# A change to a kernel

A Trainium2 kernel in Tile for eight cores. Each change is traced through the code before it is run; then its result is given, and at the end why.

## The inputs

From the reference program:

~~~python
kernel_name = 'mk_seq_postln_d1_jaxref_r8_92af12'
~~~

The reference program's inputs, by name, type and shape, before any split over the cores:

~~~text
L0_attn_x: bfloat16 [8, 1024, 128]
L0_attn_gamma: bfloat16 [128]
L0_attn_beta: bfloat16 [128]
L0_attn_f_in_w: bfloat16 [512, 128]
L0_attn_f_conv_w: bfloat16 [256, 1, 4]
L0_attn_f_conv_b: bfloat16 [256]
L0_attn_f_xproj_w: bfloat16 [40, 256]
L0_attn_f_dt_w: bfloat16 [256, 8]
L0_attn_f_dt_b: bfloat16 [256]
L0_attn_f_A_log: bfloat16 [256, 16]
L0_attn_f_D: bfloat16 [256]
L0_attn_f_out_w: bfloat16 [128, 256]
L0_attn_b_in_w: bfloat16 [512, 128]
L0_attn_b_conv_w: bfloat16 [256, 1, 4]
L0_attn_b_conv_b: bfloat16 [256]
L0_attn_b_xproj_w: bfloat16 [40, 256]
L0_attn_b_dt_w: bfloat16 [256, 8]
L0_attn_b_dt_b: bfloat16 [256]
L0_attn_b_A_log: bfloat16 [256, 16]
L0_attn_b_D: bfloat16 [256]
L0_attn_b_out_w: bfloat16 [128, 256]
L0_ffn_Wg: bfloat16 [128, 8]
L0_ffn_bg: bfloat16 [8]
L0_ffn_W0: bfloat16 [8, 128, 512]
L0_ffn_b0: bfloat16 [8, 512]
L0_ffn_W1: bfloat16 [8, 128, 512]
L0_ffn_b1: bfloat16 [8, 512]
L0_ffn_W2: bfloat16 [8, 512, 128]
L0_ffn_b2: bfloat16 [8, 128]
~~~

## The kernel

This version passes the check below. Lines that stand in the diff are not repeated here, as marked.

~~~python
import concourse.bass as bass
import concourse.tile as tile
from concourse import mybir
F32 = mybir.dt.float32
FR = mybir.dt.float32r
BF = mybir.dt.bfloat16
HF = mybir.dt.float16
ACT = mybir.ActivationFunctionType
ALU = mybir.AluOpType
AX = mybir.AxisListType
EPS = 1e-5
T = 1024
K = 512
def input_shard_spec():
    return {"L0_attn_x": (("core_a", "core_b", "hbm"), None, None)}
def kernel(tc, ins, outs):
    nc = tc.nc
    out = outs[0]
    x = ins["L0_attn_x"]
    dirs = ("f", "b")
    def P_(d, name):
        return ins["L0_attn_%s_%s" % (d, name)]
# ... lines 23 to 30 stand in the diff
        nc.sync.dma_start(out=X[0][:], in_=xv[0])
        inw, cw, xpw, dtw, alog, outw, vec, rows = {}, {}, {}, {}, {}, {}, {}, {}
        vlist = {"f": [("gamma", ins["L0_attn_gamma"][:].rearrange("(h p) -> h p", h=1), 1),
                       ("beta", ins["L0_attn_beta"][:].rearrange("(h p) -> h p", h=1), 1)],
                 "b": [("b0", ins["L0_ffn_b0"][:].rearrange("e (c p) -> (e c) p", p=128), 32),
                       ("b1", ins["L0_ffn_b1"][:].rearrange("e (c p) -> (e c) p", p=128), 32)]}
        for d in dirs:
            for nm in ("conv_b", "dt_b", "D"):
                vlist[d].append((d + nm, P_(d, nm)[:].rearrange("(h p) -> h p", h=2), 2))
            NV = sum(n for _, _, n in vlist[d])
            vec[d] = cp.tile([NV, 128], BF, name="vec" + d)
            r0 = 0
            for nm, ap, n in vlist[d]:
                rows[nm] = (d, r0)
                r0 += n
        qs_ = {"f": (nc.scalar, nc.sync), "b": (nc.sync, nc.sync)}
        for d in dirs:
            e0, e1 = qs_[d]
            inw[d] = cp.tile([128, 4, 128], BF, name="inw" + d)
            e0.dma_start(out=inw[d][:], in_=P_(d, "in_w")[:, :].rearrange("(c p) k -> p c k", p=128))
            cw[d] = cp.tile([128, 2, 4], BF, name="cw" + d)
            e1.dma_start(out=cw[d][:], in_=P_(d, "conv_w")[:, 0, :].rearrange("(h p) j -> p h j", p=128))
            for i, (nm, ap, n) in enumerate(vlist[d]):
                r0 = rows[nm][1]
                (e0, e1)[i % 2].dma_start(out=vec[d][r0:r0 + n, :], in_=ap)
            if d == "f":
                nc.sync.dma_start(out=X[1][:], in_=xv[1])
            xpw[d] = cp.tile([40, 256], BF, name="xpw" + d)
            e1.dma_start(out=xpw[d][:], in_=P_(d, "xproj_w")[:, :])
            dtw[d] = cp.tile([128, 2, 8], BF, name="dtw" + d)
            e0.dma_start(out=dtw[d][:], in_=P_(d, "dt_w")[:, :].rearrange("(h p) r -> p h r", p=128))
            alog[d] = cp.tile([128, 2, 16], BF, name="alog" + d)
            e1.dma_start(out=alog[d][:], in_=P_(d, "A_log")[:, :].rearrange("(h p) n -> p h n", p=128))
            outw[d] = cp.tile([128, 256], BF, name="outw" + d)
            e1.dma_start(out=outw[d][:], in_=P_(d, "out_w")[:, :])
        Wg = cp.tile([128, 8], BF, name="Wg")
        nc.sync.dma_start(out=Wg[:], in_=ins["L0_ffn_Wg"][:, :])
        bg = cp.tile([1, 8], BF, name="bg")
        nc.sync.dma_start(out=bg[:], in_=ins["L0_ffn_bg"][:].rearrange("(o e) -> o e", o=1))
        b2 = cp.tile([8, 128], BF, name="b2")
        nc.sync.dma_start(out=b2[:], in_=ins["L0_ffn_b2"][:, :])
        W0 = cp.tile([128, 8, 512], BF, name="W0")
        W1 = cp.tile([128, 8, 512], BF, name="W1")
        W2 = cp.tile([128, 8, 4, 128], BF, name="W2")
        ones = cp.tile([128, 128], BF, name="ones")
        nc.vector.memset(ones[:], 1.0)
        mhalf = cp.tile([128, 8], F32, name="mhalf")
        nc.vector.memset(mhalf[:], -0.5)
        ident = cp.tile([128, 128], BF, name="ident")
        nc.gpsimd.affine_select(out=ident[:], in_=ones[:], pattern=[[-1, 128]], compare_op=ALU.is_equal,
                                fill=0.0, base=0, channel_multiplier=1)
        identr = cp.tile([128, 128], FR, name="identr")
        nc.vector.tensor_copy(out=identr[:], in_=ident[:])
        ident32 = cp.tile([128, 128], F32, name="ident32")
        nc.vector.tensor_copy(out=ident32[:], in_=ident[:])
        xhi = cp.tile([128, T + 6], HF, name="xhi")
        xlo = cp.tile([128, T + 6], HF, name="xlo")
        for t in (xhi, xlo):
            nc.gpsimd.memset(t[:, 0:3], 0.0)
            nc.gpsimd.memset(t[:, T + 3:T + 6], 0.0)
        r = cp.tile([128, 8, 128], F32, name="r")
        vecT, aneg, dgD, outwT, chi, clo, zwT, xpT, dtT, hst = {}, {}, {}, {}, {}, {}, {}, {}, {}, {}
        c_dram = {(d, q): dp.tile([16, K], F32, name="cd%s%d" % (d, q)) for d in dirs for q in range(2)}
        u32, sz, dt, duT, BT = {}, {}, {}, {}, {}
        def col(nm, i=0):
            d, r0 = rows[nm]
            return vecT[d][:, r0 + i:r0 + i + 1]
        scan_ctx = tc.sbuf_pool(name="scan", bufs=2)
        wp = scan_ctx.__enter__()
        def weights(d):
            vps = pp.tile([128, vec[d].shape[0]], BF, name="vps", **MM)
            n = vec[d].shape[0]
            nc.tensor.transpose(vps[:], vec[d][:], ident[0:n, 0:n])
# ... lines 104 to 114 stand in the diff
                nc.tensor.matmul(ps[:], lhsT=inw[d][:, h, :], rhs=dg[:].rearrange("p a b -> p (a b)"), start=True, stop=True)
                nc.scalar.copy(out=chi[d][:, h, :, :].rearrange("p a b -> p (a b)"), in_=ps[:])
                nc.vector.tensor_tensor(out=clo[d][:, h, :, :].rearrange("p a b -> p (a b)"), in0=ps[:],
                                        in1=chi[d][:, h, :, :].rearrange("p a b -> p (a b)"), op=ALU.subtract)
                yield
            tz = pp.tile([128, 2, 128], BF, name="tz", **MM)
# ... lines 121 to 127 stand in the diff
                nc.tensor.transpose(tx[:, h, :], xpw[d][:, h * 128:(h + 1) * 128], ident[0:40, 0:40])
            nc.scalar.copy(out=xpT[d][:, :, 0:8], in_=tx[:, :, 0:8])
# ... lines 130 to 136 stand in the diff
            nc.vector.tensor_copy(out=dtT[d][:], in_=td[:])
            aneg[d] = cp.tile([128, 2, 16], F32, name="aneg" + d)
            nc.scalar.activation(out=aneg[d][:], in_=alog[d][:], func=ACT.Exp)
            nc.vector.tensor_scalar_mul(aneg[d][:], aneg[d][:], -1.0)
            dgD[d] = cp.tile([128, 2, 128], F32, name="dgD" + d)
            for h in range(2):
                nc.vector.tensor_scalar_mul(dgD[d][:, h, :], ident32[:], col(d + "D", h))
            outwT[d] = cp.tile([128, 2, 128], F32, name="owT" + d)
            to = pp.tile([128, 2, 128], BF, name="to", **MM)
            for h in range(2):
                nc.tensor.transpose(to[:, h, :], outw[d][:, h * 128:(h + 1) * 128], ident[:])
            nc.scalar.copy(out=outwT[d][:], in_=to[:])
            hst[d] = cp.tile([128, 16, 2], F32, name="hst" + d)
            yield
        def ln(q):
            st = wp.tile([128, 4, 6], F32, name="st")
            mv = wp.tile([128, 4, 2], F32, name="mv")
            for c in range(4):
                nc.vector.bn_stats(out=st[:, c, :], in_=X[q][:, c, :])
                nc.vector.bn_aggr(out=mv[:, c, :], in_=st[:, c, :])
            rstd = wp.tile([128, 4], F32, name="rstd")
            nc.vector.tensor_scalar_add(rstd[:], mv[:, :, 1], EPS)
            nc.gpsimd.tensor_tensor(out=rstd[:], in0=rstd[:], in1=mhalf[:, 0:4], op=ALU.pow)
            yield
            xh = wp.tile([128, 4, 128], F32, name="xh", bufs=1)
            for c in range(4):
                nc.vector.tensor_scalar(out=xh[:, c, :], in0=X[q][:, c, :], scalar1=mv[:, c, 0:1], scalar2=rstd[:, c:c + 1],
                                        op0=ALU.subtract, op1=ALU.mult)
            tp = pp.tile([128, 4, 128], F32, name="tp", **MM)
            for c in range(4):
                nc.tensor.transpose(tp[:, c, :], xh[:, c, :], ident32[:])
            yield
            sl = slice(3 + q * K, 3 + q * K + K)
            x32 = wp.tile([128, K], F32, name="x32", bufs=1)
            nc.scalar.activation(out=xhi[:, sl].rearrange("k (p c) -> k c p", c=4), in_=tp[:], func=ACT.Identity,
                                 scale=col("gamma"), bias=col("beta"))
            nc.vector.tensor_scalar(out=x32[:].rearrange("k (p c) -> k c p", c=4), in0=tp[:],
                                    scalar1=col("gamma"), scalar2=col("beta"), op0=ALU.mult, op1=ALU.add)
# ... lines 175 to 187 stand in the diff
                pu.append(ps)
                k = 0
                for j in range(4):
                    o = 3 + q * K + (j - 3 if d == "f" else 3 - j)
# ... lines 192 to 218 stand in the diff
                nc.scalar.activation(out=dt[key][:, h, :], in_=ps2[:], func=ACT.Softplus, bias=col(d + "dt_b", h))
            yield
# ... lines 221 to 230 stand in the diff
                for c in range(2):
# ... lines 232 to 242 stand in the diff
        next(l0)
        next(w)
        next(l0)
        next(w)
# ... lines 247 to 258 stand in the diff
            yield 3
            nc.sync.dma_start(out=W1[:], in_=ins["L0_ffn_W1"][:, :, :].rearrange("e p h -> p e h"))
            yield
            nc.sync.dma_start(out=W0[:], in_=ins["L0_ffn_W0"][:, :, :].rearrange("e p h -> p e h"))
# ... lines 263 to 268 stand in the diff
        yps = {}
        mt = {}
        cnt = [0]
        def diag(i):
            ph, np_ = pairs[i]
            key = phases[ph][0:2]
            n = np_ * 2
            Dg = wp.tile([128, 4, 128, 2], FR, name="Dg", bufs=3)
            if i % 5 in (1, 3):
                for j in range(2):
                    nc.gpsimd.affine_select(out=Dg[:, :, :, j], in_=BT[key][:, :, n + j:n + j + 1].to_broadcast([128, 4, 128]),
                                            pattern=[[0, 4], [-1, 128]], compare_op=ALU.is_equal, fill=0.0, base=0, channel_multiplier=1)
            else:
                for c in range(4):
                    for j in range(2):
                        nc.scalar.activation(out=Dg[:, c, :, j], in_=ident[:], func=ACT.Copy, scale=BT[key][:, c, n + j:n + j + 1])
            return Dg
        def qmm(i, h, Dg):
            key = phases[pairs[i][0]][0:2]
            Q = pp.tile([128, K, 2], F32, name="Q%d" % h, tag="Q%d" % h)
            for c in range(4):
                nc.tensor.matmul(Q[:, c * 128:(c + 1) * 128, :].rearrange("p t j -> p (t j)"), lhsT=duT[key][:, c, h * 128:(h + 1) * 128],
                                 rhs=Dg[:, c, :, :].rearrange("p t j -> p (t j)"), start=True, stop=True)
            return Q
        def ymm(i, j):
            ph, np_ = pairs[i]
            key = phases[ph][0:2]
            if np_ == 0 and j == 0:
                yps[ph] = [pp.tile([128, K], F32, name="y%d" % h, tag="y%d" % h) for h in range(2)]
                for h in range(2):
                    nc.tensor.matmul(yps[ph][h][:], lhsT=dgD[key[0]][:, h, :], rhs=u32[key][:, h, :], start=True, stop=False)
# ... lines 300 to 305 stand in the diff
            for h in range(2):
# ... lines 307 to 312 stand in the diff
                for h in range(2):
# ... lines 314 to 327 stand in the diff
            key = phases[ph][0:2]
            Cbs[g] = wp.tile([128, 4, K], F32, name="Cb", bufs=2)
            nc.sync.dma_start(out=Cbs[g][:], in_=c_dram[key][np_ * 2:np_ * 2 + 4, :].unsqueeze(0).to_broadcast([128, 4, K]))
        LAG = 2
        NP = len(pairs)
        gen = background()
        marks = [0]
        quota = 0.0
        def pump(n):
            for _ in range(n):
                v = next(gen, None)
                if v is not None:
                    marks[0] = v
        ms = tc.manual_schedule()
# ... lines 342 to 500 stand in the diff
~~~

## The check

Each version is built for the chip and then run in the instruction-level simulator with its race detector on. The run must end, and the outputs must be finite and agree with the reference within bounds. A version can fail by a data race, a semaphore race, a deadlock, NaN or inf, wrong values, a read of memory that it has not written, or a refusal by the build. The simulator fills memory that was never written with NaN and refuses most reads of bytes that still belong to an earlier tile. Tile gives a tile its slot at its first write; tiles of one tag take their slots in the order in which the code first writes them, while other ready work may be reordered; a deadlock over slots is found when the kernel is built. The race detector takes semaphore waits and drains, with what follows from them, as order. Queue order serves between TensorE's matmuls and transposes, except in the row-tile case below; on another engine it does not order a compute instruction's write after an earlier compute instruction's read, whatever the distance. It also counts as data races, when nothing orders them, two engines on one PSUM bank and 32-partition quadrant, reads included; two matmuls from different row tiles of one tiling mode into one bank and quadrant; and two Pool instructions in which different Q7 cores both read or both write the same 16 partitions, the cores being counted from each operand's start partition. A wait on an engine's compute instruction covers its earlier compute instructions. Most reads of SBUF or PSUM bytes last written under another tensor's name are refused, padding included.

## Change 1, to the kernel above

~~~diff
--- before.py
+++ after.py
@@ -23,8 +23,9 @@
     with (
         tc.sbuf_pool(name="const", bufs=1) as cp,
         tc.tile_pool(name="dram", bufs=1, space=bass.MemoryType.DRAM) as dp,
-        tc.psum_pool(name="ps", bufs=1) as pp,
     ):
+        ps_ctx = tc.psum_pool(name="ps", bufs=1)
+        pp = ps_ctx.__enter__()
         MM = dict(tag="mm", bufs=2)
         X = [cp.tile([128, 4, 128], BF, name="X%d" % q) for q in range(2)]
         xv = x[0].rearrange("(q p c) d -> q p c d", p=128, c=4)
@@ -104,11 +105,11 @@
             vecT[d] = cp.tile([128, n], F32, name="vecT" + d)
             nc.vector.tensor_copy(out=vecT[d][:], in_=vps[:])
             yield
-            chi[d] = wp.tile([128, 2, 4, 128], HF, name="chi", bufs=1)
-            clo[d] = wp.tile([128, 2, 4, 128], BF, name="clo", bufs=1)
-            zwT[d] = wp.tile([128, 2, 128], BF, name="zwT", bufs=1)
-            for h in range(2):
-                dg = wp.tile([128, 4, 128], BF, name="dg")
+            chi[d] = wp.tile([128, 2, 4, 128], HF, name="chi", bufs=2)
+            clo[d] = wp.tile([128, 2, 4, 128], BF, name="clo", bufs=2)
+            zwT[d] = wp.tile([128, 2, 128], BF, name="zwT", bufs=2)
+            for h in range(2):
+                dg = wp.tile([128, 4, 128], BF, name="dg", bufs=1)
                 nc.vector.tensor_tensor(out=dg[:], in0=ident[:].unsqueeze(1).to_broadcast([128, 4, 128]),
                                         in1=cw[d][:, h, :].unsqueeze(2).to_broadcast([128, 4, 128]), op=ALU.mult)
                 ps = pp.tile([128, 512], F32, name="psw", **MM)
@@ -121,7 +122,7 @@
             for h in range(2):
                 nc.tensor.transpose(tz[:, h, :], inw[d][:, 2 + h, :], ident[:])
             nc.scalar.copy(out=zwT[d][:], in_=tz[:])
-            xpT[d] = wp.tile([128, 2, 96], F32, name="xpT", bufs=1)
+            xpT[d] = wp.tile([128, 2, 96], F32, name="xpT", bufs=2)
             nc.gpsimd.memset(xpT[d][:], 0.0)
             tx = pp.tile([128, 2, 40], BF, name="tx", **MM)
             for h in range(2):
@@ -130,7 +131,7 @@
             nc.scalar.copy(out=xpT[d][:, :, 32:96].rearrange("p h (a b) -> p h a b", a=2)[:, :, :, 0:16],
                            in_=tx[:, :, 8:40].rearrange("p h (a b) -> p h a b", a=2))
             yield
-            dtT[d] = wp.tile([8, 2, 128], FR, name="dtT", bufs=1)
+            dtT[d] = wp.tile([8, 2, 128], FR, name="dtT", bufs=2)
             td = pp.tile([8, 2, 128], BF, name="td", **MM)
             for h in range(2):
                 nc.tensor.transpose(td[:, h, :], dtw[d][:, h, :], ident[:])
@@ -175,13 +176,26 @@
             nc.vector.tensor_sub(out=xlo[:, sl], in0=x32[:], in1=xhi[:, sl])
             nc.gpsimd.tensor_scalar_mul(r[:, q * 4:q * 4 + 4, :], X[q][:], 2.0)
             yield
-        def stage(d, q):
+        def stage(d, q, bg=True):
             key = (d, q)
             u32[key] = wp.tile([128, 2, K], F32, name="u32", bufs=3)
             sz[key] = wp.tile([128, 2, K], F32, name="sz", bufs=3)
             dt[key] = wp.tile([128, 2, K], F32, name="dt", bufs=3)
             duT[key] = wp.tile([128, 4, 256], FR, name="duT", bufs=3)
             BT[key] = wp.tile([128, 4, 16], F32, name="BT", bufs=3)
+            def zmm():
+                pz = []
+                for h in range(2):
+                    ps2 = pp.tile([128, 512], F32, name="psz", **MM)
+                    pz.append(ps2)
+                    for k, xt in enumerate((xhi, xlo)):
+                        nc.tensor.matmul(ps2[:], lhsT=zwT[d][:, h, :], rhs=xt[:, 3 + q * K:3 + q * K + K], start=(k == 0), stop=(k == 1))
+                return pz
+            if bg:
+                pz = zmm()
+                for h in range(2):
+                    nc.scalar.copy(out=sz[key][:, h, :], in_=pz[h][:])
+                yield
             pu = []
             for h in range(2):
                 ps = pp.tile([128, 512], F32, name="psu", **MM)
@@ -192,27 +206,30 @@
                     for wt, xt in ((chi, xhi), (chi, xlo), (clo, xhi)):
                         nc.tensor.matmul(ps[:], lhsT=wt[d][:, h, j, :], rhs=xt[:, o:o + K], start=(k == 0), stop=(k == 11))
                         k += 1
-                    if j == 1:
-                        yield
-                yield
+                        if k == 6:
+                            yield
+                if h == 0:
+                    yield
             for h in range(2):
                 nc.scalar.activation(out=u32[key][:, h, :], in_=pu[h][:], func=ACT.Silu, bias=col(d + "conv_b", h))
-            for h in range(2):
-                ps2 = pp.tile([128, 512], F32, name="psz", **MM)
-                for k, xt in enumerate((xhi, xlo)):
-                    nc.tensor.matmul(ps2[:], lhsT=zwT[d][:, h, :], rhs=xt[:, 3 + q * K:3 + q * K + K], start=(k == 0), stop=(k == 1))
-                nc.scalar.activation(out=sz[key][:, h, :], in_=ps2[:], func=ACT.Silu)
+            if bg:
+                nc.scalar.activation(out=sz[key][:], in_=sz[key][:], func=ACT.Silu)
+            else:
+                pz = zmm()
+                for h in range(2):
+                    nc.scalar.activation(out=sz[key][:, h, :], in_=pz[h][:], func=ACT.Silu)
             yield
             ps = pp.tile([96, K], F32, name="psx", **MM)
             for h in range(2):
                 nc.tensor.matmul(ps[:], lhsT=xpT[d][:, h, :], rhs=u32[key][:, h, :], start=(h == 0), stop=(h == 1))
-            xr = wp.tile([8, K], FR, name="xr", bufs=1)
-            nc.vector.tensor_copy(out=xr[:], in_=ps[0:8, :])
-            bc = wp.tile([96, K], F32, name="bc", bufs=1)
+                if h == 0:
+                    yield
+            xr = wp.tile([8, K], FR, name="xr", tag="xh", bufs=1)
+            nc.scalar.copy(out=xr[:], in_=ps[0:8, :])
+            bc = wp.tile([96, K], F32, name="bc", tag="x32", bufs=1)
             nc.scalar.copy(out=bc[:], in_=ps[:])
             nc.sync.dma_start(out=c_dram[key][:], in_=bc[64:80, :])
             yield
-            pd = []
             for h in range(2):
                 ps2 = pp.tile([128, K], F32, name="psd", **MM)
                 nc.tensor.matmul(ps2[:], lhsT=dtT[d][:, h, :], rhs=xr[:], start=True, stop=True)
@@ -221,10 +238,10 @@
             pb = pp.tile([128, 4, 16], F32, name="pb", **MM)
             for c in range(4):
                 nc.tensor.transpose(pb[:, c, :], bc[32:48, c * 128:(c + 1) * 128], ident32[32:48, 32:48])
+            du = wp.tile([128, 2, K], FR, name="du", bufs=1)
+            for h in range(2):
+                nc.vector.tensor_mul(out=du[:, h, :], in0=dt[key][:, h, :], in1=u32[key][:, h, :])
             nc.vector.tensor_copy(out=BT[key][:], in_=pb[:])
-            du = wp.tile([128, 2, K], FR, name="du", bufs=1)
-            for h in range(2):
-                nc.vector.tensor_mul(out=du[:, h, :], in0=dt[key][:, h, :], in1=u32[key][:, h, :])
             yield
             for c2 in range(2):
                 pt = pp.tile([128, 2, 256], F32, name="pt", **MM)
@@ -232,11 +249,88 @@
                     for h in range(2):
                         t0 = (c2 * 2 + c) * 128
                         nc.tensor.matmul(pt[:, c, h * 128:(h + 1) * 128], lhsT=du[:, h, t0:t0 + 128], rhs=identr[:], start=True, stop=True)
-                nc.vector.tensor_copy(out=duT[key][:, c2 * 2:c2 * 2 + 2, :], in_=pt[:])
+                nc.scalar.copy(out=duT[key][:, c2 * 2:c2 * 2 + 2, :], in_=pt[:])
             yield
         def run(g):
             for _ in g:
                 pass
+        def norm(wp, src, dst, n, tag):
+            st = wp.tile([128, n, 6], F32, name="st" + tag)
+            mv = wp.tile([128, n, 2], F32, name="mv" + tag)
+            for c in range(n):
+                nc.vector.bn_stats(out=st[:, c, :], in_=src[:, c, :])
+            for c in range(n):
+                nc.vector.bn_aggr(out=mv[:, c, :], in_=st[:, c, :])
+            rs = wp.tile([128, n], F32, name="rs" + tag)
+            nc.vector.tensor_scalar_add(rs[:], mv[:, :, 1], EPS)
+            nc.gpsimd.tensor_tensor(out=rs[:], in0=rs[:], in1=mhalf[:, 0:n], op=ALU.pow)
+            yield
+            for c in range(n):
+                nc.vector.tensor_scalar(out=dst[:, c, :], in0=src[:, c, :], scalar1=mv[:, c, 0:1], scalar2=rs[:, c:c + 1],
+                                        op0=ALU.subtract, op1=ALU.mult)
+        Wg32 = cp.tile([128, 8], F32, name="Wg32")
+        nc.vector.tensor_copy(out=Wg32[:], in_=Wg[:])
+        bg32 = cp.tile([1, 8], F32, name="bg32")
+        nc.vector.tensor_copy(out=bg32[:], in_=bg[:])
+        one32 = cp.tile([1, 128], F32, name="one32")
+        nc.vector.memset(one32[:], 1.0)
+        xTs, wgts, accs = {}, {}, {}
+        GP = [pp, MM]
+        def gating(th, gp):
+            ps_, MM_ = GP
+            c0 = th * 4
+            x1 = gp.tile([128, 4, 128], F32, name="x1%d" % th)
+            yield from norm(gp, r[:, c0:c0 + 4, :], x1, 4, "a%d" % th)
+            yield
+            tp = ps_.tile([128, 4, 128], F32, name="tp1", **MM_)
+            for c in range(4):
+                nc.tensor.transpose(tp[:, c, :], x1[:, c, :], ident32[:])
+            xT32 = gp.tile([128, 4, 128], F32, name="xT32%d" % th)
+            nc.scalar.copy(out=xT32[:], in_=tp[:])
+            xT = xTs[th] = gp.tile([128, 4, 128], HF, name="xT%d" % th)
+            nc.scalar.copy(out=xT[:], in_=tp[:])
+            yield
+            lg = ps_.tile([128, 4, 8], F32, name="lg", **MM_)
+            for c in range(4):
+                nc.tensor.matmul(lg[:, c, :], lhsT=xT32[:, c, :], rhs=Wg32[:], start=True, stop=False)
+                nc.tensor.matmul(lg[:, c, :], lhsT=one32[:], rhs=bg32[:], start=False, stop=True)
+            ls = gp.tile([128, 4, 8], F32, name="ls%d" % th)
+            nc.scalar.copy(out=ls[:], in_=lg[:])
+            yield
+            mx = gp.tile([128, 4, 8], F32, name="mx%d" % th)
+            rep = gp.tile([128, 4, 8], F32, name="rep%d" % th)
+            for c in range(4):
+                nc.vector.max(out=mx[:, c, :], in_=ls[:, c, :])
+            e1 = gp.tile([128, 4, 8], F32, name="e1%d" % th)
+            nc.vector.tensor_tensor(out=e1[:], in0=ls[:], in1=mx[:, :, 0:1].to_broadcast([128, 4, 8]), op=ALU.subtract)
+            nc.scalar.activation(out=e1[:], in_=e1[:], func=ACT.Exp)
+            nc.vector.memset(mx[:, :, 2:8], 3.0e38)
+            for c in range(4):
+                nc.vector.match_replace(out=rep[:, c, :], in_to_replace=mx[:, c, :], in_values=ls[:, c, :], imm_value=-3.0e38)
+            nc.vector.tensor_tensor(out=rep[:], in0=rep[:], in1=ls[:], op=ALU.not_equal)
+            yield
+            nc.vector.tensor_mul(out=e1[:], in0=e1[:], in1=rep[:])
+            sm = gp.tile([128, 4], F32, name="sm%d" % th)
+            nc.vector.reduce_sum(out=sm[:], in_=e1[:], axis=AX.X)
+            nc.vector.reciprocal(out=sm[:], in_=sm[:])
+            wgt = wgts[th] = gp.tile([128, 4, 8], F32, name="wgt%d" % th)
+            nc.vector.tensor_tensor(out=wgt[:], in0=e1[:], in1=sm[:].unsqueeze(2).to_broadcast([128, 4, 8]), op=ALU.mult)
+            wb = gp.tile([128, 4, 8], BF, name="wb%d" % th)
+            nc.vector.tensor_copy(out=wb[:], in_=wgt[:])
+            yield
+            tw = ps_.tile([8, 4, 128], BF, name="tw", **MM_)
+            for c in range(4):
+                nc.tensor.transpose(tw[:, c, :], wb[:, c, :], ident[:])
+            wT = gp.tile([8, 4, 128], BF, name="wT%d" % th)
+            nc.scalar.copy(out=wT[:], in_=tw[:])
+            yield
+            pb = ps_.tile([128, 4, 128], F32, name="pb", **MM_)
+            for c in range(4):
+                nc.tensor.matmul(pb[:, c, :], lhsT=wT[:, c, :], rhs=b2[:], start=True, stop=True)
+            yield
+            acc = accs[th] = gp.tile([128, 4, 128], F32, name="acc%d" % th)
+            nc.vector.tensor_tensor(out=acc[:], in0=pb[:], in1=x1[:], op=ALU.add)
+            yield
         w = weights("f")
         next(w)
         l0 = ln(0)
@@ -247,12 +341,12 @@
         next(l0)
         run(w)
         run(l0)
-        run(stage("f", 0))
+        run(stage("f", 0, False))
+        run(ln(1))
+        run(weights("b"))
         def background():
-            yield from ln(1)
             yield from stage("f", 1)
             yield 1
-            yield from weights("b")
             yield from stage("b", 1)
             yield 2
             yield from stage("b", 0)
@@ -263,6 +357,10 @@
             yield
             nc.sync.dma_start(out=W2[:], in_=ins["L0_ffn_W2"][:, :, :].rearrange("e (c p) k -> p e c k", p=128))
             yield
+            while 2 not in done:
+                yield
+            yield from gating(1, cp)
+            yield 4
         phases = [("f", 0, True), ("f", 1, False), ("b", 1, True), ("b", 0, False)]
         pairs = [(ph, np_) for ph in range(4) for np_ in range(8)]
         state = {}
@@ -300,6 +398,7 @@
             for h in range(2):
                 nc.tensor.matmul(yps[ph][h][:], lhsT=identr[:], rhs=mt[(i, j)][:, h, :], start=False, stop=(np_ == 7 and j == 1))
         ygs = {}
+        done = set()
         def finish_y(ph):
             key = phases[ph][0:2]
             yg = ygs[ph] = wp.tile([128, 2, K], F32, name="yg", bufs=1)
@@ -307,6 +406,7 @@
                 nc.vector.tensor_tensor(out=yg[:, h, :], in0=yps[ph][h][:], in1=sz[key][:, h, :], op=ALU.mult)
         def finish_o(ph):
             d, q = phases[ph][0:2]
+            done.add(ph)
             po = pp.tile([128, 4, 128], F32, name="po", **MM)
             ygv = ygs[ph][:].rearrange("k h (p c) -> k h c p", c=4)
             for c in range(4):
@@ -314,14 +414,13 @@
                     nc.tensor.matmul(po[:, c, :], lhsT=ygv[:, h, c, :], rhs=outwT[d][:, h, :], start=(h == 0), stop=(h == 1))
             nc.vector.tensor_tensor(out=r[:, q * 4:q * 4 + 4, :], in0=po[:], in1=r[:, q * 4:q * 4 + 4, :], op=ALU.add)
         As = {}
-        def exps(i):
+        def exps(i, h):
             ph, np_ = pairs[i]
             d, q = key = phases[ph][0:2]
-            for h in range(2):
-                for j in range(2):
-                    n = np_ * 2 + j
-                    a = As[(i, h, j)] = wp.tile([128, K], F32, name="a", bufs=8)
-                    nc.scalar.activation(out=a[:], in_=dt[key][:, h, :], func=ACT.Exp, scale=aneg[d][:, h, n:n + 1])
+            for j in range(2):
+                n = np_ * 2 + j
+                a = As[(i, h, j)] = wp.tile([128, K], F32, name="a", bufs=7)
+                nc.scalar.activation(out=a[:], in_=dt[key][:, h, :], func=ACT.Exp, scale=aneg[d][:, h, n:n + 1])
         Cbs = {}
         def cload(g):
             ph, np_ = pairs[g * 2]
@@ -342,159 +441,100 @@
         ms.__enter__()
         cload(0)
         Dgs = {0: diag(0)}
-        exps(0)
+        exps(0, 0)
+        exps(0, 1)
         Dgs[1] = diag(1)
-        rates = [2.3] * 8 + [1.7] * 8 + [1.4] * 16
         for i in range(NP + LAG + 1):
+            if i < NP and i % 2 == 0 and i // 2 + 1 < NP // 2:
+                need = pairs[i + 2][0]
+                while marks[0] < need:
+                    pump(1)
+                cload(i // 2 + 1)
             if i < NP:
                 ph, np_ = pairs[i]
                 d, q, first = phases[ph]
-                if i % 2 == 0 and i // 2 + 1 < NP // 2:
-                    need = pairs[i + 2][0]
-                    while marks[0] < need:
-                        pump(1)
-                    cload(i // 2 + 1)
-                Qs = [qmm(i, 0, Dgs[i]), None]
-            if LAG <= i < NP + LAG:
-                ymm(i - LAG, 0)
-            if i < NP:
-                Qs[1] = qmm(i, 1, Dgs[i])
                 Hs = [wp.tile([128, 2, K], F32, name="H", bufs=4) for j in range(2)]
-                for h in range(2):
+            for h in range(2):
+                if i < NP:
+                    Q = qmm(i, h, Dgs[i])
                     for j in range(2):
                         n = np_ * 2 + j
                         a = As[(i, h, j)]
                         init = 0.0 if first else hst[d][:, n, h:h + 1]
                         H = Hs[j]
                         if d == "f":
-                            nc.vector.tensor_tensor_scan(out=H[:, h, :], data0=a[:], data1=Qs[h][:, :, j], initial=init, op0=ALU.mult, op1=ALU.add)
+                            nc.vector.tensor_tensor_scan(out=H[:, h, :], data0=a[:], data1=Q[:, :, j], initial=init, op0=ALU.mult, op1=ALU.add)
                         else:
-                            nc.vector.tensor_tensor_scan(out=H[:, h, ::-1], data0=a[:, ::-1], data1=Qs[h][:, ::-1, j], initial=init, op0=ALU.mult, op1=ALU.add)
+                            nc.vector.tensor_tensor_scan(out=H[:, h, ::-1], data0=a[:, ::-1], data1=Q[:, ::-1, j], initial=init, op0=ALU.mult, op1=ALU.add)
+                if LAG <= i < NP + LAG:
+                    ymm(i - LAG, h)
                 if i + 1 < NP:
-                    exps(i + 1)
-                if i + 2 < NP:
-                    Dgs[i + 2] = diag(i + 2)
-                for j in range(2):
-                    n = np_ * 2 + j
-                    H = Hs[j]
-                    if first:
-                        e = K - 1 if d == "f" else 0
-                        nc.scalar.copy(out=hst[d][:, n, :], in_=H[:, :, e])
-                    m = wp.tile([128, 2, K], FR, name="m", bufs=5)
-                    eng = nc.vector if cnt[0] % 16 == 15 else nc.gpsimd
-                    cnt[0] += 1
-                    eng.tensor_tensor(out=m[:], in0=H[:], in1=Cbs[i // 2][:, n % 4, :].unsqueeze(1).to_broadcast([128, 2, K]), op=ALU.mult)
-                    mt[(i, j)] = m
-            if LAG <= i < NP + LAG:
-                ymm(i - LAG, 1)
-            if i - LAG - 1 >= 0 and pairs[i - LAG - 1][1] == 7:
-                finish_o(pairs[i - LAG - 1][0])
-            if LAG <= i < NP + LAG and pairs[i - LAG][1] == 7:
-                finish_y(pairs[i - LAG][0])
-            if i < NP:
-                quota += rates[i]
-                pump(int(quota))
-                quota -= int(quota)
+                    exps(i + 1, h)
+                if h == 1:
+                    if i + 2 < NP:
+                        Dgs[i + 2] = diag(i + 2)
+                    if i < NP:
+                        for j in range(2):
+                            n = np_ * 2 + j
+                            H = Hs[j]
+                            if first:
+                                e = K - 1 if d == "f" else 0
+                                nc.scalar.copy(out=hst[d][:, n, :], in_=H[:, :, e])
+                            m = wp.tile([128, 2, K], FR, name="m", bufs=5)
+                            eng = nc.vector if cnt[0] % 16 == 15 else nc.gpsimd
+                            cnt[0] += 1
+                            eng.tensor_tensor(out=m[:], in0=H[:], in1=Cbs[i // 2][:, n % 4, :].unsqueeze(1).to_broadcast([128, 2, K]), op=ALU.mult)
+                            mt[(i, j)] = m
+                    if i - LAG - 1 >= 0 and pairs[i - LAG - 1][1] == 7:
+                        finish_o(pairs[i - LAG - 1][0])
+                    if LAG <= i < NP + LAG and pairs[i - LAG][1] == 7:
+                        finish_y(pairs[i - LAG][0])
+                if i < NP:
+                    pump(1)
+        pump(100)
         ms.__exit__(None, None, None)
         scan_ctx.__exit__(None, None, None)
-        Wg32 = cp.tile([128, 8], F32, name="Wg32")
-        nc.vector.tensor_copy(out=Wg32[:], in_=Wg[:])
-        bg32 = cp.tile([1, 8], F32, name="bg32")
-        nc.vector.tensor_copy(out=bg32[:], in_=bg[:])
-        one32 = cp.tile([1, 128], F32, name="one32")
-        nc.vector.memset(one32[:], 1.0)
-        def norm(wp, src, dst, n, tag):
-            st = wp.tile([128, n, 6], F32, name="st" + tag)
-            mv = wp.tile([128, n, 2], F32, name="mv" + tag)
-            for c in range(n):
-                nc.vector.bn_stats(out=st[:, c, :], in_=src[:, c, :])
-                nc.vector.bn_aggr(out=mv[:, c, :], in_=st[:, c, :])
-            rs = wp.tile([128, n], F32, name="rs" + tag)
-            nc.vector.tensor_scalar_add(rs[:], mv[:, :, 1], EPS)
-            nc.gpsimd.tensor_tensor(out=rs[:], in0=rs[:], in1=mhalf[:, 0:n], op=ALU.pow)
-            for c in range(n):
-                nc.vector.tensor_scalar(out=dst[:, c, :], in0=src[:, c, :], scalar1=mv[:, c, 0:1], scalar2=rs[:, c:c + 1],
-                                        op0=ALU.subtract, op1=ALU.mult)
-        with tc.sbuf_pool(name="moe", bufs=2) as wp:
+        ps_ctx.__exit__(None, None, None)
+        with tc.sbuf_pool(name="moe", bufs=2) as wp, tc.psum_pool(name="ps2", bufs=1) as p2:
+            GP[:] = [p2, dict(tag="pg", bufs=3)]
             every = [wp.tile([128, 8, 4, 128], BF, name="every%d" % th, bufs=1) for th in range(2)]
             mine = [wp.tile([128, 4, 128], BF, name="mine%d" % th, bufs=1) for th in range(2)]
-            xTs, wgts, accs = {}, {}, {}
+            ov = out[:, :, :].rearrange("r (q p c) d -> q p r c d", p=128, c=4)
+            k = 0
             for th in (1, 0):
-                c0 = th * 4
-                x1 = wp.tile([128, 4, 128], F32, name="x1")
-                norm(wp, r[:, c0:c0 + 4, :], x1, 4, "a")
-                tp = pp.tile([128, 4, 128], F32, name="tp1", **MM)
-                for c in range(4):
-                    nc.tensor.transpose(tp[:, c, :], x1[:, c, :], ident32[:])
-                xT32 = wp.tile([128, 4, 128], F32, name="xT32")
-                nc.vector.tensor_copy(out=xT32[:], in_=tp[:])
-                xT = wp.tile([128, 4, 128], HF, name="xT")
-                nc.scalar.copy(out=xT[:], in_=tp[:])
-                xTs[th] = xT
-                lg = pp.tile([128, 4, 8], F32, name="lg", **MM)
-                for c in range(4):
-                    nc.tensor.matmul(lg[:, c, :], lhsT=xT32[:, c, :], rhs=Wg32[:], start=True, stop=False)
-                    nc.tensor.matmul(lg[:, c, :], lhsT=one32[:], rhs=bg32[:], start=False, stop=True)
-                ls = wp.tile([128, 4, 8], F32, name="ls")
-                nc.vector.tensor_copy(out=ls[:], in_=lg[:])
-                mx = wp.tile([128, 4, 8], F32, name="mx")
-                rep = wp.tile([128, 4, 8], F32, name="rep")
-                for c in range(4):
-                    nc.vector.max(out=mx[:, c, :], in_=ls[:, c, :])
-                nc.vector.memset(mx[:, :, 2:8], 3.0e38)
-                for c in range(4):
-                    nc.vector.match_replace(out=rep[:, c, :], in_to_replace=mx[:, c, :], in_values=ls[:, c, :], imm_value=-3.0e38)
-                nc.vector.tensor_tensor(out=rep[:], in0=rep[:], in1=ls[:], op=ALU.not_equal)
-                e1 = wp.tile([128, 4, 8], F32, name="e1")
-                nc.vector.tensor_tensor(out=e1[:], in0=ls[:], in1=mx[:, :, 0:1].to_broadcast([128, 4, 8]), op=ALU.subtract)
-                nc.scalar.activation(out=e1[:], in_=e1[:], func=ACT.Exp)
-                nc.vector.tensor_mul(out=e1[:], in0=e1[:], in1=rep[:])
-                sm = wp.tile([128, 4], F32, name="sm")
-                nc.vector.reduce_sum(out=sm[:], in_=e1[:], axis=AX.X)
-                nc.vector.reciprocal(out=sm[:], in_=sm[:])
-                wgt = wp.tile([128, 4, 8], F32, name="wgt")
-                wgts[th] = wgt
-                nc.vector.tensor_tensor(out=wgt[:], in0=e1[:], in1=sm[:].unsqueeze(2).to_broadcast([128, 4, 8]), op=ALU.mult)
-                wb = wp.tile([128, 4, 8], BF, name="wb")
-                nc.vector.tensor_copy(out=wb[:], in_=wgt[:])
-                tw = pp.tile([8, 4, 128], BF, name="tw", **MM)
-                for c in range(4):
-                    nc.tensor.transpose(tw[:, c, :], wb[:, c, :], ident[:])
-                wT = wp.tile([8, 4, 128], BF, name="wT")
-                nc.vector.tensor_copy(out=wT[:], in_=tw[:])
-                pb = pp.tile([128, 4, 128], F32, name="pb", **MM)
-                for c in range(4):
-                    nc.tensor.matmul(pb[:, c, :], lhsT=wT[:, c, :], rhs=b2[:], start=True, stop=True)
-                acc = wp.tile([128, 4, 128], F32, name="acc")
-                accs[th] = acc
-                nc.vector.tensor_tensor(out=acc[:], in0=pb[:], in1=x1[:], op=ALU.add)
-            for th in (1, 0):
+                if th == 0:
+                    run(gating(0, wp))
                 xr = xTs[th][:].rearrange("p c k -> p (c k)")
                 acc, wgt = accs[th], wgts[th]
                 for e in range(8):
                     hg = wp.tile([128, 4, 512], HF, name="hg", bufs=3)
                     for c in range(4):
-                        pg = pp.tile([128, 512], F32, name="pg", tag="Q%d" % (c % 2))
-                        ph = pp.tile([128, 512], F32, name="ph", **MM)
+                        pg = p2.tile([128, 512], F32, name="pg", tag="pg", bufs=3)
+                        ph = p2.tile([128, 512], F32, name="ph", tag="ph", bufs=3)
                         nc.tensor.matmul(pg[:], lhsT=W1[:, e, c * 128:(c + 1) * 128], rhs=xr, start=True, stop=True)
                         nc.tensor.matmul(ph[:], lhsT=W0[:, e, c * 128:(c + 1) * 128], rhs=xr, start=True, stop=True)
                         sg = wp.tile([128, 512], HF, name="sg", bufs=4)
                         nc.scalar.activation(out=sg[:], in_=pg[:], func=ACT.Silu, bias=col("b1", e * 4 + c))
-                        nc.vector.scalar_tensor_tensor(out=hg[:, c, :], in0=ph[:], scalar=col("b0", e * 4 + c), in1=sg[:],
-                                                       op0=ALU.add, op1=ALU.mult)
-                    py = pp.tile([128, 4, 128], F32, name="py", tag="y%d" % (e % 2))
+                        if k % 3 == 2:
+                            hb = wp.tile([128, 512], HF, name="hb", bufs=3)
+                            nc.scalar.activation(out=hb[:], in_=ph[:], func=ACT.Identity, bias=col("b0", e * 4 + c))
+                            nc.gpsimd.tensor_tensor(out=hg[:, c, :], in0=hb[:], in1=sg[:], op=ALU.mult)
+                        else:
+                            nc.vector.scalar_tensor_tensor(out=hg[:, c, :], in0=ph[:], scalar=col("b0", e * 4 + c), in1=sg[:],
+                                                           op0=ALU.add, op1=ALU.mult)
+                        k += 1
+                    py = p2.tile([128, 4, 128], F32, name="py", tag="py", bufs=2)
                     for t in range(4):
                         for c in range(4):
                             nc.tensor.matmul(py[:, t, :], lhsT=hg[:, c, t * 128:(t + 1) * 128], rhs=W2[:, e, c, :],
                                              start=(c == 0), stop=(c == 3))
-                    for t in range(4):
-                        nc.vector.scalar_tensor_tensor(out=acc[:, t, :], in0=py[:, t, :], scalar=wgt[:, t, e:e + 1],
-                                                       in1=acc[:, t, :], op0=ALU.mult, op1=ALU.add)
-                norm(wp, acc[:], mine[th], 4, "b")
+                    ty = wp.tile([128, 4, 128], F32, name="ty", bufs=3)
+                    nc.vector.tensor_tensor(out=ty[:], in0=py[:], in1=wgt[:, :, e:e + 1].to_broadcast([128, 4, 128]), op=ALU.mult)
+                    (nc.vector if e == 7 else nc.gpsimd).tensor_tensor(out=acc[:], in0=acc[:], in1=ty[:], op=ALU.add)
+                run(norm(wp, acc[:], mine[th], 4, "b"))
                 with tc.collective(replica_groups=[list(range(8))], shared_outs=[every[th][:]], sems=1) as cc:
                     (recv,) = cc.sems
                     cc.remote_dma_broadcast_einops(every[th][:], mine[th][:], remote_sem=recv, repeat="R p c k -> S p R c k")
                     cc.wait_inc(recv, 16, acquire=[every[th][:]])
-                ov = out[:, :, :].rearrange("r (q p c) d -> q p r c d", p=128, c=4)
                 for rr in range(8):
                     (nc.sync, nc.scalar)[rr % 2].dma_start(out=ov[th][:, rr, :, :], in_=every[th][:, rr, :, :])
~~~

### Trace

1. The hunks, in order.
   - Pool `ps` becomes a hand-entered context.
   - In `weights`, `chi`, `clo`, `zwT`, `xpT` and `dtT` go to `bufs=2`, and `dg` to 1.
   - `stage` gains `bg`, an early z product copied raw to `sz`, new yield points, `xr` on tag `xh`, `bc` on tag `x32`, ScalarE copies, and `du` before the `BT` copy.
   - `norm` and `gating` become generators. `Wg32`, `bg32` and `one32` move earlier.
   - `ln(1)` and `weights("b")` run before the background, which ends with `gating(1, cp)`.
   - `done` is added, `exps` is split by h, and `a` drops to 7.
   - The main loop pumps once per h.
   - A new PSUM pool `ps2` has tags `pg` 3, `ph` 3 and `py` 2. `hb` and `ty` are added, with GpSimd multiplies and adds.

2. PSUM space. `Q0` and `Q1` are [128,512,2] fp32, 4096 B, two banks each. With `y0`, `y1` and two `mm` slots that is 4+2+2 = 8 banks. After `ps_ctx.__exit__`, `ps2` holds 3+3+2 = 8. `gating(0, wp)` takes `ps_, MM_ = GP` at its first step, after `GP[:] = [p2, dict(tag="pg", bufs=3)]`, so it adds no tag. `gating(1, cp)` starts earlier and holds `pp`.

3. SBUF space, in bytes per partition rounded to 32.
   - Const: X 2048, inw 2048, cw 64, vec 512, xpw 1024, dtw 64, alog 128, outw 1024, Wg+bg+b2 320, W0–W2 24576, ones/mhalf/idents 1568, xhi+xlo 4160, r 4096, vecT 320, aneg 256, dgD 2048, owT 2048, hst 256, and Wg32/bg32/one32 576. This is 47136.
   - `gating(1)` adds st/mv/rs 160, x1 2048, xT32 2048, xT 1024, five 128s 640, sm+wb 96, wT 1024 and acc 2048, which is 9088. Const is 56224.
   - Scan: u32/sz/dt/duT 49152, BT 768, Dg 12288, yg 4096, a 14336, H 16384, m 20480, Cb 16384, du 4096, xh 2048, x32 2048, chi+clo 8192, zwT 1024, xpT 1536, dtT 2048, dg 1024, and ln's small tiles 320. This is 156224.
   - The total is 212448. The Trainium skill's SBUF page gives 224 − 16 = about 208 KiB usable. It fits by about 400 bytes. The moe pool is far smaller than scan.

4. Can `po` in `finish_o` find both `mm` slots held by the suspended generator? That would be a slot deadlock. One background stage yields after z, at k=6 of h=0, after h=0, at k=6 of h=1 (both `pu` held), after the Silus, inside psx, after bc, after dt, after BT and after duT: ten yields, then the mark.
   - Mark 1 is pump 11. Stage (b,1) is pumps 12–21 and mark 2 is 22. Stage (b,0) is 23–32 and mark 3 is 33.
   - `finish_o` runs at i = 10, 18, 26 and 34 at h=1 before that half's pump. At i=10, 2·10+1 = 21 pumps have run: the stage stands at its last yield, both `pt` copied. At i=18, 37 have run, past the three weight loads. At i=26 the generator spins on `while 2 not in done`. After it, 11 pumps cover gating's nine yields and `yield 4`, so i=34 is clear.
   No `po` meets held slots.

5. Do the marks come in time? At i=6, 12 pumps have run and mark 1 came at 11. At i=14, 28 against 22. At i=22, 45 against 33. So `BT`, `duT` and `c_dram` of each phase are written before `diag(i + 2)` and `cload` name them.

6. Stage tiles have three slots and four users. `sz` of (b,0) is first written at pump 23, i=11 h=0. The last read of (f,0)'s `sz` is `finish_y(0)` at i=9. Its `duT` ends at `qmm(7)`, and its `dt` at the exps emitted at i=6. The release precedes the reuse in code order.

7. Shared tags. `xr` follows `xh` of `ln(0)`, whose reads are four transposes already written. `ln(1)` follows the whole of stage (f,0), and later stages run one at a time. `bc` and `x32` go the same way, and sizes agree at 2048 B. `bc` is written over its 96 partitions before 32:48 and 64:80 are read.

8. `weights("b")` now runs while stage (f,1) still needs the f weights. The two slots of `chi`, `clo`, `zwT`, `xpT` and `dtT` hold both directions. `dg` with one slot is written, multiplied and freed before the next.

9. Main-loop rings.
   - `a`: four are live before i. Scans of half h free two before `exps(i + 1, h)` takes two, within seven.
   - `m`: at i, `ymm(i - 2, 0)` and `ymm(i - 2, 1)` precede the new pair; four are live of five.
   - `Dg`: `diag(i + 2)` follows `qmm(i, 1)`.
   - `Cb`: group g+1 is loaded at even i, after the last multiply with group g−1.
   - `y0`/`y1`: `finish_y` at i=8p+9 precedes the next start at 8p+10.
   The h passed to `ymm` is its j, so every pair accumulates j=0 then j=1 and stops at np 7. On trips 32 and 33 only `ymm` and `finish_y` run; trip 34 runs the last `finish_o`.

10. Gating values. Rows 4–7 of `r` come from phases 1 and 2, and `done` gains 2 inside the call that adds the second. `e1` reads `mx[:, :, 0:1]` before columns 2:8 are overwritten; `match_replace` reads afterwards. `rep` is made before the yield and multiplied after it. `pb` holds one `mm` slot across a yield. `pump(100)` runs out what remains of the generator.

11. Is each new operand legal? GpSimd multiplies `hb` by `sg` and adds `ty` to `acc`, all SBUF; PSUM is read by ScalarE for `hb` and VectorE for `ty`, with one PSUM input there. The PSUM page of the Trainium skill bars GpSimd from PSUM, and no such operand appears. `wgt[:, :, e:e+1]` broadcasts a [128,4,1] view. All three start at partition 0, so each Q7 core keeps its own partitions. `hb` in fp16 adds a small rounding.

12. z path: raw `sz` is copied from both `psz`, then Silu in place over all of it; both halves are written first. `run(norm(...))` exhausts the generator, so `mine` is filled before the broadcast. The collective keeps `recv`, 16 and the order th=1, 0.

13. Weighing. The thinnest points are the about 400 spare bytes and `po` at i=10. The first closes on the sum in step 3, the second on the count of 21 in step 4. No data, value or order fault was found, so the forecast is a pass, with a build refusal for space as the leading alternative.

Verdict before the run: it passes the check (chance of passing: 83 in 100).

### Result

The version passed the check.

## Why change 1 passed

A near version deadlocked:

~~~text
concourse.bass_interp.DeadlockException: Deadlock detected!
Tile du_980 (needed by I-981, InstTensorTensor from kernel.py::243) is waiting for a slot of tag 'du' (without tag= or offset=, a tile's tag is its name) of pool 'scan' (bufs=1); all of that tag's slots are held by yg_972.
Tile Cb_1108 (needed by I-1109, InstDMACopy from kernel.py::425) is waiting for a slot of tag 'Cb' (without tag= or offset=, a tile's tag is its name) of pool 'scan' (bufs=2); all of that tag's slots are held by Cb_880, Cb_984.
If the tiles on a line above must be live at the same time, raise bufs= for their tag or give some of them another tag.
[cut]
~~~

From that version to this one:

~~~diff
--- before.py
+++ after.py
@@ -110,5 +110,5 @@
             zwT[d] = wp.tile([128, 2, 128], BF, name="zwT", bufs=2)
             for h in range(2):
-                dg = wp.tile([128, 4, 128], BF, name="dg")
+                dg = wp.tile([128, 4, 128], BF, name="dg", bufs=1)
                 nc.vector.tensor_tensor(out=dg[:], in0=ident[:].unsqueeze(1).to_broadcast([128, 4, 128]),
                                         in1=cw[d][:, h, :].unsqueeze(2).to_broadcast([128, 4, 128]), op=ALU.mult)
@@ -358,4 +358,6 @@
             nc.sync.dma_start(out=W2[:], in_=ins["L0_ffn_W2"][:, :, :].rearrange("e (c p) k -> p e c k", p=128))
             yield
+            while 2 not in done:
+                yield
             yield from gating(1, cp)
             yield 4
@@ -397,11 +399,13 @@
                 nc.tensor.matmul(yps[ph][h][:], lhsT=identr[:], rhs=mt[(i, j)][:, h, :], start=False, stop=(np_ == 7 and j == 1))
         ygs = {}
+        done = set()
         def finish_y(ph):
             key = phases[ph][0:2]
-            yg = ygs[ph] = wp.tile([128, 2, K], F32, name="yg", tag="du", bufs=1)
+            yg = ygs[ph] = wp.tile([128, 2, K], F32, name="yg", bufs=1)
             for h in range(2):
                 nc.vector.tensor_tensor(out=yg[:, h, :], in0=yps[ph][h][:], in1=sz[key][:, h, :], op=ALU.mult)
         def finish_o(ph):
             d, q = phases[ph][0:2]
+            done.add(ph)
             po = pp.tile([128, 4, 128], F32, name="po", **MM)
             ygv = ygs[ph][:].rearrange("k h (p c) -> k h c p", c=4)
@@ -416,5 +420,5 @@
             for j in range(2):
                 n = np_ * 2 + j
-                a = As[(i, h, j)] = wp.tile([128, K], F32, name="a", bufs=8)
+                a = As[(i, h, j)] = wp.tile([128, K], F32, name="a", bufs=7)
                 nc.scalar.activation(out=a[:], in_=dt[key][:, h, :], func=ACT.Exp, scale=aneg[d][:, h, n:n + 1])
         Cbs = {}
~~~

The place most easily broken is the single slot of `du`. `finish_y` writes `yg`, and only the matmuls of `finish_o`, one trip later, finish reading it. Between the two calls the generator still advances.

Each stage takes ten pumps and writes `du` in its ninth. Stage (b,1) occupies pumps 12 to 21, so its `du` falls in pump 20. That is i=9, h=1, issued by `pump(1)` after `finish_y(0)` in the same trip. `finish_o(0)` follows at i=10, h=1.

In the near version, `yg` carried `tag="du", bufs=1`. The message says du_980 waits for a slot held by yg_972. The reader that frees the slot is written later and cannot go first: its `po` shares tag `mm` with the `pt` tiles of pump 21, whose matmuls read `du`, and tiles of one tag take slots in the order of the code. That order rule comes from the check's description and the pair from the message.

The `Cb` line is likely the stall spreading: later loads wait for multiplies that cannot proceed.

The passing version writes `yg = ygs[ph] = wp.tile([128, 2, K], F32, name="yg", bufs=1)`. Its tag is then its own name, so `du` waits only for the previous stage's `du`, read by `pt` matmuls already issued. The extra 4096 bytes fit, at 212448 of about 212,800, because one slot less of `a` and of `dg` gives back 3072.

The deadlock is found while building, so nothing of the near version reaches a chip.

The trace in hindsight. The forecast was right. Step 4 decided most: its pump arithmetic places stage (b,1) at pumps 12–21 and clears `po`. It was not applied to `du` and `yg`, the pair that the near version tripped on; step 3 merely counts them as separate 4096-byte tiles.

Step 5 is false in "At i=22, 45 against 33": two pumps per trip over 22 trips give 44. The mark at 33 is still met.

The space sum in step 3 recounts to 56224 + 156224 = 212448, and the pass settles that the build accepts it. The pass also settles, for build and simulator, the `po` question.

To carry over. When a kernel advances a generator between a tile's write and its last read, count pump by pump which single-slot tags the generator claims in that gap; do not let the waiting tile share a tag with one of them.
